# A change to a kernel

A Trainium2 kernel in raw Bass. Each change is traced through the code before it is run; then its result is given, and at the end why.

## The inputs

From the reference program:

~~~python
kernel_name = 'mk_vit_tower_d2_tok_img256_r4_e4b103'
~~~

The reference program's inputs, by name, type and shape:

~~~text
x: float32 [4, 3, 224, 224]
L0_tok_ln1_g: float32 [192]
L0_tok_ln1_b: float32 [192]
L0_tok_W1: float32 [192, 64]
L0_tok_b1: float32 [64]
L0_tok_ln2_g: float32 [64]
L0_tok_ln2_b: float32 [64]
L0_tok_Wp1: float32 [64, 64]
L0_tok_bp1: float32 [64]
L0_tok_lnp_g: float32 [64]
L0_tok_lnp_b: float32 [64]
L0_tok_Wp2: float32 [64, 64]
L0_tok_bp2: float32 [64]
L0_attn_wq: float32 [64, 64]
L0_attn_wk: float32 [64, 64]
L0_attn_wv: float32 [64, 64]
L0_attn_wa: float32 [64, 128]
L0_attn_wg: float32 [64, 64]
L0_attn_wo: float32 [64, 64]
L0_attn_gn_weight: float32 [64]
L0_attn_gn_bias: float32 [64]
L0_attn_bias: float32 [64]
L0_ffn_sW1: float32 [64, 64]
L0_ffn_sb1: float32 [64]
L0_ffn_sW2: float32 [64, 128]
L0_ffn_sb2: float32 [128]
L0_ffn_sW3: float32 [128, 64]
L0_ffn_sb3: float32 [64]
L0_ffn_eW1: float32 [4, 64, 128]
L0_ffn_eb1: float32 [4, 128]
L0_ffn_eW2: float32 [4, 128, 64]
L0_ffn_eb2: float32 [4, 64]
L0_ffn_eW3: float32 [4, 64, 64]
L0_ffn_eb3: float32 [4, 64]
L0_ffn_gW: float32 [64, 4]
L0_ffn_gb: float32 [4]
L1_attn_Q: float32 [8, 32, 64]
L1_attn_K: float32 [8, 32, 64]
L1_attn_VO: float32 [8, 64, 64]
L1_ffn_router_w: float32 [8, 64]
L1_ffn_w1: float32 [8, 64, 64]
L1_ffn_b1: float32 [8, 64]
L1_ffn_w2: float32 [8, 64, 64]
L1_ffn_b2: float32 [8, 64]
~~~

## The kernel

This version passes the check below. Parts that the changes do not touch are left out, as marked.

~~~python
from contextlib import ExitStack
import numpy as np
import concourse.bass as bass
from concourse import mybir
from concourse.alu_op_type import AluOpType as ALU
F32 = mybir.dt.float32
F32R = mybir.dt.float32r
ACT = mybir.ActivationFunctionType
AX = mybir.AxisListType
B, C, IMG, PS = 4, 3, 224, 8
NP = IMG // PS
TOK = NP * NP
HALF = TOK // 2
HCOL = NP // 2
D = 64
FEAT = C * PS * PS
KF = FEAT // 2
REP = 3
EPS = 1e-5
T = 112
NT = TOK // T
HEADS, R = 8, 32
HG = 4
NH = B * HEADS
TURN = 0
LEAD = 15
E0, E1 = 4, 8
GT = 98
NGT = HALF // GT
HROWS = 98
GROUPS = 7
class Tally:
    def __init__(self, start=0):
        self.n, self.reg = start, 0
    def one(self):
        self.n += 1
        return 1
    def now(self):
        return self.reg + self.n
    def next(self):
        return self.reg + self.n + 1
def repeat(engine, start, stop, per, body):
    before = {t: t.n for t in per}
    with engine.Fori(start, stop) as i:
        for t, k in per.items():
            t.reg = (i - start) * k if start else i * k
        body(i)
        for t, k in per.items():
            assert t.n - before[t] == k, (t.n - before[t], k)
    for t, k in per.items():
        t.n, t.reg = before[t] + k * (stop - start), 0
TABLE_A = [("ident", 128), ("center", 128), ("mean", 128), ("w1", 2 * D), ("wp1", 128), ("wp2", 128),
# ... lines 53 to 59 left out
TABLE_B = [("ident", 128), ("center", 128), ("mean", 128), ("router", 2 * E1), ("mw1", E1 * 128),
           ("mw2", E1 * 128), ("mb2", 128), ("sel1", E1 * 128), ("idx1", E1), ("mb1", E1)]
def columns(table):
    at, out = 0, {}
    for name, n in table:
        out[name] = (at, at + n)
        at += n
    return out, at
COLS_A, WIDTH_A = columns(TABLE_A)
COLS_B, WIDTH_B = columns(TABLE_B)
def build(nc, x, table_a, table_b, out):
    ctx = ExitStack()
    with ctx:
        def sem(name):
            return ctx.enter_context(nc.semaphore(name))
        def sb(stack, name, shape, dt=F32):
            return stack.enter_context(nc.sbuf_tensor(name, shape, dt))
        wb = sb(ctx, "wb", [128, WIDTH_B])
        H = sb(ctx, "H", [128, B, HALF])
        xhat = sb(ctx, "xhat", [128, B, HALF])
        eps = sb(ctx, "eps", [128, 1])
        VB = sb(ctx, "VB", [128, HEADS, 2 * D + 2])
        XV = sb(ctx, "XV", [T, B, NT, D])
        reg1 = ExitStack()
        X = sb(reg1, "X", [T, C, PS, IMG])
# ... lines 85 to 103 left out
        QKH = sb(reg1, "QKH", [128, 2, B * 2, TOK], F32R)
        QKL = sb(reg1, "QKL", [128, 2, B * 2, TOK], F32R)
        reg2 = ExitStack()
        wa = sb(reg2, "wa", [128, WIDTH_A])
        sq = sb(reg2, "sq", [128, B, HALF])
        rs = sb(reg2, "rs", [128, B, HALF])
        XF = sb(reg2, "XF", [D, B, TOK])
        reg2.close()
        reg2 = ExitStack()
        Qs = sb(reg2, "Qs", [HROWS, 4, TOK], F32R)
        Ks = sb(reg2, "Ks", [HROWS, 4, TOK], F32R)
        XVs = sb(reg2, "XVs", [T, 4, NT * D])
        VBs = sb(reg2, "VBs", [128, 4, 2 * D + 2])
        PT = sb(reg2, "PT", [T, 2, TOK])
        CT = sb(reg2, "CT", [128, 4 * T])
        mx = sb(reg2, "mx", [T, 2, NT])
        mxf = sb(reg2, "mxf", [T, NT])
        mhl = sb(reg2, "mhl", [T, 2 * NT], F32R)
        mT = sb(reg2, "mT", [2 * NT, T], F32R)
        zi = sb(reg2, "zi", [T, NT])
        part = sb(reg2, "part", [T, 2, NT * D])
        OUT = sb(reg2, "OUT", [T, 2 * B, NT * D])
        reg2.close()
        reg1.close()
        reg1 = ExitStack()
        g1 = sb(reg1, "g1", [128, 2, E1, HALF])
        wT1 = sb(reg1, "wT1", [96, 2, HALF], F32R)
        sel1r = sb(reg1, "sel1r", [96, E1, 128], F32R)
        gate1 = Gate(lambda n, shape, dt=F32: sb(reg1, n, shape, dt), E1)
        sqm = sb(reg1, "sqm", [128, B, HALF])
        rsm = sb(reg1, "rsm", [128, B, HALF])
        OT = sb(reg1, "OT", [T, 2, 4, 128])
        reg1.close()
        row_store = [nc.dram_tensor(f"row_store{n}", (2, TOK), F32, kind="Internal").ap() for n in range(4)]
        P = ctx.enter_context(nc.psum_tensor("P", [128, 8, 512], F32))
        def bank(n, w=HALF):
            return P[:, n, 0:w]
        def A(name, rows=128):
            lo, hi = COLS_A[name]
            return wa[0:rows, lo:hi]
        def Bt(name, rows=128):
            lo, hi = COLS_B[name]
            return wb[0:rows, lo:hi]
        def col(name, n=0, rows=128):
            lo = COLS_A[name][0] + n
            return wa[0:rows, lo:lo + 1]
        def square_buf(S):
            return sqm if S == 5 else sq
        def rstd_buf(S):
            return rsm if S == 5 else rs
        TOK2, POOL3, GATE, MOE0, ATT, MOE1 = range(6)
        pixels_in, wa_in, wb_in = sem("pixels_in"), sem("wa_in"), sem("wb_in")
        xf_in = [sem(f"xf_in{b}") for b in range(B)]
        vec_step, act_step = sem("vec_step"), sem("act_step")
        eps_set, woy_ready, sel0_ready, sel1_ready = sem("eps_set"), sem("woy_ready"), sem("sel0_ready"), sem("sel1_ready")
        stats_ready, sd_ready, xn_ready = sem("stats_ready"), sem("sd_ready"), sem("xn_ready")
        turned, xT_ready, patch_full, t0_done = sem("turned"), sem("xT_ready"), sem("patch_full"), sem("t0_done")
        vo_full, vb_ready = sem("vo_full"), sem("vb_ready")
        centred, squared, var_full, rstd_ready, normed = (sem("centred"), sem("squared"), sem("var_full"),
                                                          sem("rstd_ready"), sem("normed"))
        main_full, t1_ready, silu_ready, h0_ready = sem("main_full"), sem("t1_ready"), sem("silu_ready"), sem("h0_ready")
        h_ready = sem("h_ready")
        logits_full, expo_in, expo_out, gates_ready = (sem("logits_full"), sem("expo_in"), sem("expo_out"),
                                                       sem("gates_ready"))
        hid_full, hid_done = sem("hid_full"), sem("hid_done")
        wbc_full, wbc_done, moe_full = sem("wbc_full"), sem("wbc_done"), sem("moe_full")
        qk_full, qk_hi, qk_lo = sem("qk_full"), sem("qk_hi"), sem("qk_lo")
        xv_full, xv_done, slots_set = sem("xv_full"), sem("xv_done"), sem("slots_set")
        slot_in = [sem(f"slot_in{s}") for s in range(4)]
        value_in = [sem(f"value_in{s}") for s in range(4)]
        mrow_in = [sem(f"mrow_in{s}") for s in range(4)]
        rows_out = sem("rows_out")
        max_full, max_done, mhl_ready = sem("max_full"), sem("max_done"), sem("mhl_ready")
        turn_full, turn_done = sem("turn_full"), sem("turn_done")
        st_full, exp_done, av_done, ctx_done = sem("st_full"), sem("exp_done"), sem("av_done"), sem("ctx_done")
        proj_full, proj_done = sem("proj_full"), sem("proj_done")
        sums, join_full = sem("sums"), sem("join_full")
        out_full, out_copied, stored = sem("out_full"), sem("out_copied"), [sem(f"stored{b}") for b in range(B)]
        block = ctx.enter_context(nc.Block())
        H_AFTER = {GATE: 0, MOE0: B, ATT: 2 * B, MOE1: 3 * B}
        def hid_index():
            index, n = {}, 0
            for b in range(B + 1):
                if b >= 1:
                    for e in range(E0):
                        index["l2", b - 1, e] = n
                        n += 1
                    for h in range(2):
                        index["s2", b - 1, h] = n
                        n += 1
                    index["wT", b - 1] = n
                    n += 1
                if b < B:
                    for e in range(E0):
                        for h in range(2):
# ... lines 199 to 214 left out
        def _(sync):
# ... lines 216 to 225 left out
            def fill_stacks(i, s):
                rows = slice(s * R, (s + 1) * R)
                for dst, src in ((Qs[0:R, s, :], QKH[rows, 0, i, :]), (Qs[R:2 * R, s, :], QKH[rows, 0, i, :]),
                                 (Qs[2 * R:3 * R, s, :], QKL[rows, 0, i, :]),
                                 (Ks[0:R, s, :], QKH[rows, 1, i, :]), (Ks[R:2 * R, s, :], QKL[rows, 1, i, :]),
                                 (Ks[2 * R:3 * R, s, :], QKH[rows, 1, i, :])):
                    sync.dma_start(dst.bitcast(F32), src.bitcast(F32)).then_inc(slot_in[s], 16)
            def fill_values(b, group, s):
                sync.dma_start(XVs[:, s, :], XV[:, b, :, :].rearrange("p t d -> p (t d)")).then_inc(value_in[s], 16)
                sync.dma_start(VBs[:, s, :], VB[:, group * 4 + s, :]).then_inc(value_in[s], 16)
            def rows_to_store(i, s):
                sync.wait_ge(turn_done, 4 * i + s + 1)
                sync.dma_start(row_store[s].rearrange("r (t c) -> (r t) c", c=T), mT[:, :].bitcast(F32)).then_inc(rows_out, 16)
            def rows_to_stack(i, s):
                sync.wait_ge(rows_out, 16 * (4 * i + s) + 16)
                sync.dma_start(Qs[96:98, s, :].bitcast(F32), row_store[s]).then_inc(mrow_in[s], 16)
# ... lines 242 to 244 left out
            for s in range(2):
                rows_to_store(0, s)
                rows_to_stack(0, s)
            def heads(i, b, group):
                for s in range(4):
                    on = (i + (s >= 2), (s + 2) % 4)
                    rows_to_store(*on)
                    sync.wait_ge(st_full, 7 * (4 * i + s) + 7)
                    fill_stacks(i + 1, s)
                    rows_to_stack(*on)
                    sync.wait_ge(proj_full, 4 * i + s + 1)
                    fill_values(b, group, s)
            def image(b):
                heads(2 * b, b, 1)
                heads(2 * b + 1, b + 1, 0)
            repeat(sync, 0, B - 1, {}, image)
            heads(2 * B - 2, B - 1, 1)
# ... lines 262 to 265 left out
            for b in range(B):
                sync.wait_ge(out_copied, 2 * (b + 1))
                for k in range(REP):
                    for h in range(2):
                        for jj in range(4):
                            nct = 4 if jj < 2 else 3
                            dst = rows[b, k, :, :, :][:, h * HCOL + jj:h * HCOL + min(jj + 4 * (nct - 1) + 1, HCOL):4, :]
                            sync.dma_start(dst, OT[jj * NP:(jj + 1) * NP, b % 2, 0:nct, h * D:(h + 1) * D]).then_inc(stored[b], 16)
            for b in range(B):
                sync.wait_ge(stored[b], 16 * REP * 8)
        @block.scalar
        def _(scalar):
            scalar.dma_start(wa[:, :], table_a).then_inc(wa_in, 16)
            steps = Tally()
            def deviations(g, p):
                scalar.wait_ge(stats_ready, g + 1)
                nc.scalar.activation(sd[:, p, :], mv[:, p, :, 1], ACT.Sqrt, bias=eps[0:T, :]).then_inc(sd_ready, 1)
            def turned_patches(g, p):
                scalar.wait_ge(turned, g + 1)
                for k in range(2):
                    nc.scalar.activation(xT[:, p, k, :], P[0:KF, 2 * p + k, 0:4 * T], ACT.Identity,
                                         bias=col("ln1_b", k, KF), scale=col("ln1_g", k, KF)).then_inc(xT_ready, 1)
            def tokens_out(g, p):
                scalar.wait_ge(patch_full, g + 1)
                nc.scalar.activation(
                    state.rearrange("p b (j i) -> p b j i", i=NP)[:, :, bass.ds(2 * g, 2), :].rearrange("p b j i -> p j b i"),
                    P[:, 4 + p, 0:2 * T].rearrange("p (j b i) -> p j b i", j=2, b=B), ACT.Identity,
                    bias=col("b1")).then_inc(t0_done, 1)
# ... lines 294 to 298 left out
            def cycle(g, p):
                deviations(g + 1, 1 - p)
                turned_patches(g, p)
                tokens_out(g - 1, 1 - p)
            def two(i):
                cycle(2 * i + 1, 1)
                cycle(2 * i + 2, 0)
# ... lines 306 to 310 left out
            def norm(S):
                for b in range(B):
                    scalar.wait_ge(centred, 4 * S + b + 1)
                    nc.scalar.activation(square_buf(S)[:, b, :], bank(b), ACT.Square).then_inc(squared, 1)
                for b in range(B):
                    scalar.wait_ge(var_full, 4 * S + b + 1)
                    nc.scalar.activation(rstd_buf(S)[:, b, :], bank(4 + b), ACT.Ln, bias=eps[:, :]).then_inc(act_step, steps.one())
                for b in range(B):
                    scalar.wait_ge(act_step, steps.now() - (B - 1 - b))
                    nc.scalar.activation(rstd_buf(S)[:, b, :], rstd_buf(S)[:, b, :], ACT.Exp, scale=-0.5).then_inc(rstd_ready, 1)
# ... lines 321 to 337 left out
            def exponents(gate, n):
                src, dst = (gate.dif, gate.ex) if n == 0 else (gate.d21, gate.e21)
                nc.scalar.activation(dst, src, ACT.Exp).then_inc(expo_out, 1)
            def hidden(key, dst, func, bias=None, rows=128, width=HALF):
                k = HID[key]
                scalar.wait_ge(hid_full, k + 1)
                nc.scalar.activation(dst, P[0:rows, k % 4, 0:width], func, **({} if bias is None else dict(bias=bias)))\
                  .then_inc(hid_done, 1)
            for b in range(B + 1):
# ... lines 347 to 358 left out
                if b < B:
                    for e in range(E0):
                        for h in range(2):
                            hidden(("l1", b, e, h), h1[:, e, h, :], ACT.Relu, col("eb1", e))
                            if b == 0 and e == 0 and h == 0:
                                scalar.wait_ge(expo_in, 1)
                                exponents(gate0, 0)
                    hidden(("s1", b), s1[:, :], ACT.Relu, col("sb1"))
            norm(ATT)
            for b in range(B):
# ... lines 369 to 373 left out
                scalar.wait_ge(xv_full, b + 1)
                nc.scalar.activation(XV[:, b, :, 0:D - 1], P[0:T, 4 + b, 0:NT * D].rearrange("p (t d) -> p t d", d=D)[:, :, 0:D - 1],
                                     ACT.Copy).then_inc(xv_done, 1)
            scalar.wait_ge(slots_set, 1)
            def exp_tile(k, p, first):
                scalar.wait_ge(st_full, k + 1)
                if not first:
                    scalar.wait_ge(av_done, k - 1)
                nc.scalar.activation(PT[:, p, :].rearrange("p (c n) -> p c n", c=2), P[0:T, 2 + 2 * p:4 + 2 * p, 0:HALF],
                                     ACT.Exp, scale=float(D) ** -0.5).then_inc(exp_done, 1)
            def context_out(n, first):
                scalar.wait_ge(av_done, 7 * n + 7)
                if not first:
                    scalar.wait_ge(proj_full, n)
                nc.scalar.activation(CT[:, :], P[:, 6, 0:4 * T], ACT.Copy).then_inc(ctx_done, 1)
            def four_heads(i, first=False):
                for s in range(4):
                    for u in range(NT):
                        n, step = 4 * i + s, 7 * s + u
                        exp_tile(7 * n + u, step % 2, first and step < 2)
                        if u == 0 and not (first and s == 0):
                            context_out(n - 1, first and s == 1)
            four_heads(0, True)
            repeat(scalar, 1, 8, {}, four_heads)
            context_out(NH - 1, False)
            norm(MOE1)
            scalar.wait_ge(expo_in, 3)
            exponents(gate1, 0)
            for b in range(B + 1):
                if b >= 1:
                    hidden(("wT1", b - 1), wT1[:, (b - 1) % 2, :], ACT.Copy, rows=96)
                if b < B:
                    if b >= 2:
                        scalar.wait_ge(moe_full, B + b - 1)
                    for e in range(E1):
                        hidden(("g1", b, e), g1[:, b % 2, e, :], ACT.Gelu, Bt("mb1")[:, e:e + 1])
            for b in range(B):
                scalar.wait_ge(out_full, b + 1)
                if b >= 2:
                    scalar.wait_ge(stored[b - 2], 16 * REP * 8)
                nc.scalar.activation(OT[:, b % 2, 0:3, :], P[0:T, 4 + b % 2, 0:3 * 128].rearrange("p (c n) -> p c n", c=3),
                                     ACT.Copy).then_inc(out_copied, 1)
                nc.scalar.activation(OT[0:56, b % 2, 3, :], P[0:56, 4 + b % 2, 3 * 128:4 * 128], ACT.Copy).then_inc(out_copied, 1)
        @block.gpsimd
        def _(pool):
            def heads(i, first=False):
                for s in range(1, 4):
                    pool.wait_ge(proj_done, 4 * i + s + 1)
                    if not (first and s == 1):
                        pool.wait_ge(sums, 3 * i + s - 1)
                    nc.gpsimd.tensor_tensor(OUT[:, i, :], OUT[:, i, :], part[:, s % 2, :], ALU.add).then_inc(sums, 1)
            heads(0, True)
            repeat(pool, 1, 2 * B, {}, heads)
        @block.tensor
        def _(pe):
            def mm(dst, lhsT, rhs, start=True, stop=True, **more):
                return nc.tensor.matmul(dst, lhsT, rhs, start=start, stop=stop, **more)
            pe.wait_ge(wa_in, 16)
            for h in range(2):
                last = mm(P[h * D:(h + 1) * D, 7, 0:HEADS * D], A("fold", D), A("vo", D))
            last.then_inc(vo_full, 1)
            def turn(g, p):
                pe.wait_ge(xn_ready, g + 1)
                for q in range(4):
                    for k in range(2):
                        last = nc.tensor.transpose(P[0:KF, 2 * p + k, q * T:(q + 1) * T], xn[:, p, q, k * KF:(k + 1) * KF],
                                                   A("ident", T)[:, 0:T])
                last.then_inc(turned, 1)
            def project(g, p):
                pe.wait_ge(xT_ready, 2 * g + 2)
                w1 = A("w1", KF).rearrange("p (k d) -> p k d", k=2)
                for k in range(2):
                    for h in range(2):
                        last = mm(P[h * D:(h + 1) * D, 4 + p, 0:2 * T], w1[:, k, :], xT[:, p, k, 2 * T * h:2 * T * (h + 1)],
                                  k == 0, k == 1)
                last.then_inc(patch_full, 1)
            turn(0, 0)
            def two(i):
                turn(2 * i + 1, 1)
                project(2 * i, 0)
                turn(2 * i + 2, 0)
                project(2 * i + 1, 1)
            repeat(pe, 0, 3, {}, two)
            project(6, 0)
            def norm(S, src, source, count):
                for b in range(B):
                    pe.wait_ge(source, count(b))
                    mm(bank(b), Bt("center"), src[:, b, :]).then_inc(centred, 1)
                for b in range(B):
                    pe.wait_ge(squared, 4 * S + b + 1)
                    mm(bank(4 + b), Bt("mean"), square_buf(S)[:, b, :]).then_inc(var_full, 1)
            pe.wait_ge(wb_in, 16)
            pe.wait_ge(vb_ready, 1)
# ... lines 467 to 483 left out
            def logits(weights, E, S):
                pe.wait_ge(normed, 4 * S + B)
                for b in range(B):
                    for ct in range(NGT):
                        at = (b * NGT + ct) * 2 * E
                        last = mm(P[0:GT, 4, at:at + 2 * E], xhat[:, b, ct * GT:(ct + 1) * GT], weights)
                last.then_inc(logits_full, 1)
            def bank_of(key, first):
                k = HID[key]
                if k - 4 >= first:
                    pe.wait_ge(hid_done, k - 3)
                return k % 4
            def gate_rows(key, wsp, b, first):
                n = bank_of(key, first)
                for ct in range(NGT):
                    last = nc.tensor.transpose(P[0:96, n, ct * GT:(ct + 1) * GT], wsp[:, b * NGT + ct, :].bitcast(F32),
                                               Bt("ident", GT)[:, 0:GT])
                last.then_inc(hid_full, 1)
            ew1 = A("ew1").rearrange("p (e h n) -> p e h n", e=E0, h=2)
# ... lines 503 to 505 left out
            def first_layer(b):
                for e in range(E0):
                    for h in range(2):
                        mm(bank(bank_of(("l1", b, e, h), 0)), ew1[:, e, h, :], xhat[:, b, :]).then_inc(hid_full, 1)
                mm(bank(bank_of(("s1", b), 0)), A("sw1"), xhat[:, b, :]).then_inc(hid_full, 1)
            def broadcast_gate(sel, rows, n):
                if n >= 2:
                    pe.wait_ge(wbc_done, n - 1)
                mm(bank(5 + n % 2), sel, rows).then_inc(wbc_full, 1)
            logits(A("gw"), E0, MOE0)
            first_layer(0)
            for b in range(B):
# ... lines 518 to 536 left out
                if b >= 1:
                    pe.wait_ge(h_ready, B + b)
                mm(bank(7), A("eb3", 96), wT0[:, :].bitcast(F32), True, False, skip_group_check=True)
                for h in range(2):
                    mm(P[h * D:(h + 1) * D, 7, 0:HALF], A("sw3"), s2[:, h, :], False, False, skip_group_check=True)
                for e in range(E0):
                    if e + 2 < E0:
                        broadcast_gate(sel0r[:, e + 2, :], wT0[:, :], E0 * b + e + 2)
                    pe.wait_ge(wbc_done, E0 * b + e + 1)
                    last = mm(bank(7), ew3[:, e, :], h2[:, e, :], False, e == E0 - 1, skip_group_check=True)
                last.then_inc(moe_full, 1)
            norm(ATT, H, h_ready, lambda b: B + b + 1)
            qk = A("qk").rearrange("p (q g h n) -> p q g h n", q=2, g=2, h=2)
            for b in range(B):
                pe.wait_ge(normed, 4 * ATT + b + 1)
                for k in range(8):
                    if 8 * b + k >= 4:
                        pe.wait_ge(qk_lo, 8 * b + k - 3)
                    elif b == 0:
                        pe.wait_ge(normed, 4 * ATT + B)
                    mm(bank(k % 4), qk[:, k // 4, k // 2 % 2, k % 2, :], xhat[:, b, :]).then_inc(qk_full, 1)
                pe.wait_ge(xf_in[b], 32)
                for t in range(NT):
                    last = nc.tensor.transpose(P[0:T, 4 + b, t * D:(t + 1) * D], XF[:, b, t * T:(t + 1) * T],
                                               A("ident", D)[:, 0:D])
                last.then_inc(xv_full, 1)
            pe.wait_ge(xv_done, B)
            pe.wait_ge(qk_lo, 8 * B)
            def max_tile(i, s, t, c, first=False):
                if t == 0 and c == 0:
                    pe.wait_ge(slot_in[s], 96 * (i + 1))
                if not first:
                    pe.wait_ge(max_done, 14 * (4 * i + s) + 2 * t + c - 1)
                mm(P[0:T, c, 0:HALF], Qs[0:96, s, t * T:(t + 1) * T], Ks[0:96, s, c * HALF:(c + 1) * HALF]).then_inc(max_full, 1)
            def max_turn(i, s):
                pe.wait_ge(mhl_ready, 4 * i + s + 1)
                nc.tensor.transpose(P[0:2 * NT, 0, 0:T], mhl[:, :].bitcast(F32), Bt("ident", T)[:, 0:T]).then_inc(turn_full, 1)
            def score_tile(i, s, u, p, first):
                k = 7 * (4 * i + s) + u
                if u == 0:
                    pe.wait_ge(mrow_in[s], 16 * (i + 1))
                if not first:
                    pe.wait_ge(exp_done, k - 1)
                for c in range(2):
                    last = mm(P[0:T, 2 + 2 * p + c, 0:HALF], Ks[:, s, u * T:(u + 1) * T], Qs[:, s, c * HALF:(c + 1) * HALF])
                last.then_inc(st_full, 1)
            def context_tile(i, s, u, p, first):
                n = 4 * i + s
                if u == 0:
                    pe.wait_ge(value_in[s], 32 * (i + 1))
                    if not first:
                        pe.wait_ge(ctx_done, n)
                pe.wait_ge(exp_done, 7 * n + u + 1)
                tiles = PT[:, p, :].rearrange("p (t c) -> p t c", c=T)
                xv = XVs[:, s, u * D:(u + 1) * D]
                mm(P[0:D, 6, 0:4 * T], xv, tiles[:, 0:7:2, :], u == 0, u == NT - 1)
                mm(P[D:128, 6, 0:3 * T], xv, tiles[:, 1:6:2, :], u == 0, u == NT - 1).then_inc(av_done, 1)
            def head_out(i, s, first):
                n = 4 * i + s
                pe.wait_ge(ctx_done, n + 1)
                if not first:
                    pe.wait_ge(proj_done, n)
                for k in range(4):
                    w = 2 * D + 2 if k < 3 else D + 1
                    last = mm(P[0:T, 7, k * 130:k * 130 + w], CT[:, k * T:(k + 1) * T], VBs[:, s, 0:w])
                last.then_inc(proj_full, 1)
            def four_heads(i, first=False, final=False):
                for s in range(4):
                    for u in range(NT):
                        step = 7 * s + u
                        ahead = step + LEAD
                        more = not (final and ahead >= 28)
                        tile = (i + ahead // 28, ahead // 7 % 4, ahead % 7)
                        score_tile(i, s, u, step % 2, first and step < 2)
                        if u == TURN and not (final and s == 3):
                            pe.wait_ge(max_done, 14 * (4 * i + s) + 2 * (TURN + LEAD) - 1 if more else 14 * NH - 1)
                            max_turn(i + (s == 3), (s + 1) % 4)
                            pe.wait_ge(turn_done, 4 * i + s + 2)
                        if more:
                            max_tile(*tile, 0)
                        if not (first and step == 0):
                            before = step - 1
                            context_tile(i if before >= 0 else i - 1, before // 7 % 4, before % 7, before % 2,
                                         first and before < 7)
                        if u == 2 and not (first and s == 0):
                            head_out(i if s else i - 1, (s - 1) % 4, first and s == 1)
                        if more:
                            max_tile(*tile, 1)
            for j in range(LEAD):
                if j == 8:
                    pe.wait_ge(max_done, 2 * j - 1)
                    max_turn(0, 0)
                    pe.wait_ge(turn_done, 1)
                for c in range(2):
                    max_tile(0, j // 7, j % 7, c, j == 0)
            four_heads(0, first=True)
            repeat(pe, 1, 7, {}, four_heads)
            four_heads(7, final=True)
            context_tile(7, 3, 6, 1, False)
            head_out(7, 3, False)
            pe.wait_ge(sums, 3 * 2 * B)
            ident = Bt("ident", T)
            for b in range(B):
                for t in range(NT):
                    lo, hi = t * T, (t + 1) * T
                    pieces = []
                    if lo < HALF:
                        pieces.append((0, lo, min(hi, HALF), 0))
                    if hi > HALF:
                        pieces.append((1, max(lo, HALF) - HALF, hi - HALF, max(lo, HALF) - lo))
                    for h, c0, c1, skip in pieces:
                        for group in range(2):
                            last = mm(P[h * D:(h + 1) * D, b, c0:c1], OUT[:, 2 * b + group, t * D:(t + 1) * D],
                                      ident[:, skip:skip + c1 - c0], group == 0, group == 1)
                last.then_inc(join_full, 1)
            norm(MOE1, H, h_ready, lambda b: 2 * B + b + 1)
            logits(Bt("router"), E1, MOE1)
            mw1 = Bt("mw1").rearrange("p (e n) -> p e n", e=E1)
            mw2 = Bt("mw2").rearrange("p (e n) -> p e n", e=E1)
            def hidden_layer(b):
                for e in range(E1):
                    mm(bank(bank_of(("g1", b, e), HID1)), mw1[:, e, :], xhat[:, b, :]).then_inc(hid_full, 1)
            hidden_layer(0)
            for b in range(B):
# ... lines 661 to 671 left out
                if b >= 1:
                    pe.wait_ge(h_ready, 3 * B + b)
                mm(bank(7), Bt("mb2", 96), rows.bitcast(F32), True, False)
                for e in range(E1):
                    if e + 2 < E1:
                        broadcast_gate(sel1r[:, e + 2, :], rows, at + e + 2)
                    pe.wait_ge(wbc_done, at + e + 1)
                    last = mm(bank(7), mw2[:, e, :], g1[:, b % 2, e, :], False, e == E1 - 1)
                last.then_inc(moe_full, 1)
            for b in range(B):
# ... lines 682 to 686 left out
                for ct in range(4):
                    w = T if ct < 3 else HALF - 3 * T
                    last = nc.tensor.transpose(P[0:w, 4 + b % 2, ct * 128:(ct + 1) * 128], H[:, b, ct * T:ct * T + w],
                                               Bt("ident"))
                last.then_inc(out_full, 1)
        @block.vector
        def _(vector):
            steps = Tally()
            def own():
                vector.wait_ge(vec_step, steps.now())
# ... lines 697 to 699 left out
            def pixels(g, q):
                return X.rearrange("p c r w -> p (c r) w")[:, :, bass.ds((q // 2 * HCOL + 2 * g + q % 2) * PS, PS)]
            def stats(g, p):
                for q in range(4):
                    nc.vector.bn_stats(bst[:, p, q, :], pixels(g, q)).then_inc(vec_step, steps.one())
            def moments(g, p):
                for q in range(4):
                    last = nc.vector.bn_aggr(mv[:, p, q, :], bst[:, p, q, :])
                last.then_inc(stats_ready, 1)
            def apply(g, p):
                vector.wait_ge(sd_ready, g + 1)
                nc.vector.reciprocal(ri[:, p, :], sd[:, p, :]).then_inc(vec_step, steps.one())
                own()
                for q in range(4):
                    last = nc.vector.tensor_scalar(xn[:, p, q, :].rearrange("p (r w) -> p r w", w=PS), pixels(g, q),
                                                   mv[:, p, q, 0:1], ri[:, p, q:q + 1], ALU.subtract, ALU.mult)
                last.then_inc(xn_ready, 1)
            vector.wait_ge(pixels_in, 16 * B)
# ... lines 718 to 723 left out
            def cycle(g, p):
                stats(g + 1, 1 - p)
                apply(g, p)
                moments(g + 1, 1 - p)
            def two(i):
                cycle(2 * i + 1, 1)
                cycle(2 * i + 2, 0)
# ... lines 731 to 739 left out
            last.then_inc(vb_ready, 1)
            nc.vector.tensor_scalar(ycol[:, :], col("gn_w"), 0.0, col("gn_b"), ALU.mult, ALU.add).then_inc(vec_step, steps.one())
            own()
            nc.vector.tensor_scalar(woy[:, :], A("wo"), ycol[:, :], None, ALU.mult).then_inc(woy_ready, 1)
            nc.vector.tensor_copy(sel0r[:, :, :], A("sel0", 96).rearrange("p (e n) -> p e n", e=E0)).then_inc(sel0_ready, 1)
            def norm(S):
                for b in range(B):
                    vector.wait_ge(rstd_ready, 4 * S + b + 1)
                    ins = nc.vector.tensor_tensor(xhat[:, b, :], bank(b), rstd_buf(S)[:, b, :], ALU.mult)
                    if S == TOK2:
                        ins.then_inc(vec_step, steps.one())
                        own()
                        ins = nc.vector.tensor_scalar(xhat[:, b, :], xhat[:, b, :], col("ln2_g"), col("ln2_b"), ALU.mult, ALU.add)
                    ins.then_inc(normed, 1)
# ... lines 754 to 761 left out
            def tt(o, a, b_, op):
                nc.vector.tensor_tensor(o, a, b_, op).then_inc(vec_step, steps.one())
                own()
            def reduce(o, a, op):
                nc.vector.tensor_reduce(o, a, AX.X, op).then_inc(vec_step, steps.one())
                own()
            def gating(gate, E, bias, idx, pair_softmax, asked):
                N = B * NGT * 2
                wide = [GT, N, E]
                def over(r):
                    return r.unsqueeze(2).broadcast_to(wide)
                vector.wait_ge(logits_full, asked["logits"])
# ... lines 774 to 777 left out
                reduce(gate.m[:, :], lg, ALU.max)
                nc.vector.tensor_tensor(gate.dif, lg, over(gate.m[:, :]), ALU.subtract).then_inc(expo_in, 1)
                vector.wait_ge(expo_out, asked["exp"])
                reduce(gate.m[:, :], gate.ex, ALU.add)
                nc.vector.reciprocal(gate.m[:, :], gate.m[:, :]).then_inc(vec_step, steps.one())
                own()
                tt(gate.p[:, :, :], gate.ex, over(gate.m[:, :]), ALU.mult)
                best = [gate.v1[:, :], gate.v2[:, :]]
                chosen = [gate.s1[:, :, :], gate.s2[:, :, :]]
                probs = gate.p[:, :, :]
                for r, s in zip(best, chosen):
                    reduce(r, probs, ALU.max)
                    tt(s, probs, over(r), ALU.is_equal)
                    tt(s, s, idx.unsqueeze(1).broadcast_to(wide), ALU.mult)
                    reduce(gate.m[:, :], s, ALU.max)
                    tt(s, s, over(gate.m[:, :]), ALU.is_equal)
                    if r is best[0]:
                        nc.vector.scalar_tensor_tensor(gate.a[:, :, :], s, -2.0, probs, ALU.mult, ALU.add)\
                          .then_inc(vec_step, steps.one())
                        own()
                        probs = gate.a[:, :, :]
                if pair_softmax:
                    nc.vector.tensor_tensor(gate.d21, gate.v2[:, :], gate.v1[:, :], ALU.subtract).then_inc(expo_in, 1)
                    vector.wait_ge(expo_out, asked["exp"] + 1)
                    nc.vector.tensor_scalar(gate.m[:, :], gate.e21, 1.0, None, ALU.add).then_inc(vec_step, steps.one())
                    own()
                    nc.vector.reciprocal(gate.v1[:, :], gate.m[:, :]).then_inc(vec_step, steps.one())
                    own()
                    tt(gate.v2[:, :], gate.e21, gate.v1[:, :], ALU.mult)
                else:
                    tt(gate.m[:, :], gate.v1[:, :], gate.v2[:, :], ALU.add)
                    nc.vector.tensor_scalar(gate.m[:, :], gate.m[:, :], 1e-12, None, ALU.max).then_inc(vec_step, steps.one())
                    own()
                    nc.vector.reciprocal(gate.m[:, :], gate.m[:, :]).then_inc(vec_step, steps.one())
                    own()
                    tt(gate.v1[:, :], gate.v1[:, :], gate.m[:, :], ALU.mult)
                    tt(gate.v2[:, :], gate.v2[:, :], gate.m[:, :], ALU.mult)
                tt(gate.s1[:, :, :], gate.s1[:, :, :], over(gate.v1[:, :]), ALU.mult)
                tt(gate.s2[:, :, :], gate.s2[:, :, :], over(gate.v2[:, :]), ALU.mult)
                tt(gate.p[:, :, :], gate.s1[:, :, :], gate.s2[:, :, :], ALU.add)
                w = gate.p.rearrange("p (n h) e -> p n (h e)", h=2)
                hi, lo = gate.wsp[:, :, 0:2 * E], gate.wsp[:, :, 32:32 + 2 * E]
# ... lines 820 to 823 left out
            own()
            gating(gate0, E0, A("gb", GT)[:, 0:E0], A("idx0", GT), True, {"logits": 1, "exp": 1})
            def times_gate(n, buf):
                vector.wait_ge(wbc_full, n + 1)
                nc.vector.tensor_tensor(buf, bank(5 + n % 2), buf, ALU.mult).then_inc(wbc_done, 1)
            for b in range(B):
                for e in range(E0):
                    times_gate(E0 * b + e, h2[:, e, :])
                vector.wait_ge(moe_full, b + 1)
                nc.vector.scalar_tensor_tensor(H[:, b, :], bank(7), col("sb3"), H[:, b, :], ALU.add, ALU.add)\
                  .then_inc(h_ready, 1)
            norm(ATT)
# ... lines 836 to 838 left out
                vector.wait_ge(qk_hi, n + 1)
                nc.vector.tensor_tensor(QKL[cols], bank(k % 4), QKH[cols].bitcast(F32), ALU.subtract).then_inc(qk_lo, 1)
            vector.wait_ge(xv_done, B)
            nc.vector.memset(P[D:128, 6, 3 * T:4 * T], 0.0)
            nc.vector.memset(Ks[96:98, :, :].bitcast(F32), 1.0).then_inc(slots_set, 1)
            def row_max(i, s, t, c):
                vector.wait_ge(max_full, 14 * (4 * i + s) + 2 * t + c + 1)
                nc.vector.tensor_reduce(mx[:, c, t:t + 1], bank(c)[0:T, :], AX.X, ALU.max).then_inc(max_done, 1)
            def minus_max(i, s):
                vector.wait_ge(max_done, 14 * (4 * i + s) + 14)
                nc.vector.tensor_tensor(mxf[:, :], mx[:, 0, :], mx[:, 1, :], ALU.max).then_inc(vec_step, steps.one())
                own()
                nc.vector.tensor_scalar(mhl[:, 0:NT], mxf[:, :], -1.0, None, ALU.mult).then_inc(vec_step, steps.one())
                own()
                nc.vector.scalar_tensor_tensor(mhl[:, NT:2 * NT], mxf[:, :], -1.0, mhl[:, 0:NT].bitcast(F32),
                                               ALU.mult, ALU.subtract).then_inc(mhl_ready, 1)
            def max_rows(i, s):
                vector.wait_ge(turn_full, 4 * i + s + 1)
                nc.vector.tensor_copy(mT[:, :], P[0:2 * NT, 0, 0:T]).then_inc(turn_done, 1)
            def divide(i, s):
                n = 4 * i + s
                vector.wait_ge(proj_full, n + 1)
                got = P[0:T, 7, 0:NT * (D + 1)].rearrange("p (t d) -> p t d", d=D + 1)
                nc.vector.reciprocal(zi[:, :], got[:, :, D]).then_inc(vec_step, steps.one())
                own()
                over = zi[:, :].unsqueeze(2).broadcast_to([T, NT, D])
                dst = OUT[:, i, :] if s == 0 else part[:, s % 2, :]
                if s == 3:
                    vector.wait_ge(sums, 3 * i + 1)
                elif s and not (isinstance(i, int) and i == 0):
                    vector.wait_ge(sums, 3 * i - (s == 2))
                nc.vector.tensor_tensor(dst.rearrange("p (t d) -> p t d", d=D), got[:, :, 0:D], over, ALU.mult)\
                  .then_inc(proj_done, 1)
            def four_heads(i, first=False, final=False):
                for s in range(4):
                    for u in range(NT):
                        ahead = 7 * s + u + LEAD
                        more = not (final and ahead >= 28)
                        tile = (i + ahead // 28, ahead // 7 % 4, ahead % 7)
                        if u == TURN and not (final and s == 3):
                            max_rows(i + (s == 3), (s + 1) % 4)
                        if more:
                            row_max(*tile, 0)
                        if u == 3 and not (first and s == 0):
                            divide(i if s else i - 1, (s - 1) % 4)
                        if more:
                            row_max(*tile, 1)
                            if ahead % 7 == 6:
                                minus_max(i + ahead // 28, ahead // 7 % 4)
            for j in range(LEAD):
                if j in (7, 14):
                    minus_max(0, j // 7 - 1)
                if j == 8:
                    max_rows(0, 0)
                for c in range(2):
                    row_max(0, j // 7, j % 7, c)
            four_heads(0, first=True)
            repeat(vector, 1, 7, {steps: 4 * 3}, four_heads)
            four_heads(7, final=True)
            divide(7, 3)
            for b in range(B):
                vector.wait_ge(join_full, b + 1)
                nc.vector.tensor_tensor(H[:, b, :], bank(b), H[:, b, :], ALU.add).then_inc(h_ready, 1)
            nc.vector.tensor_copy(sel1r[:, :, :], Bt("sel1", 96).rearrange("p (e n) -> p e n", e=E1)).then_inc(sel1_ready, 1)
            nc.vector.memset(gate1.wsp[:, :, :].bitcast(F32), 0.0).then_inc(vec_step, steps.one())
            own()
            norm(MOE1)
            gating(gate1, E1, None, Bt("idx1", GT), False, {"logits": 2, "exp": 3})
            for b in range(B):
                for e in range(E1):
                    times_gate(B * E0 + E1 * b + e, g1[:, b % 2, e, :])
                vector.wait_ge(moe_full, B + b + 1)
                tt(xhat[:, b, :], bank(7), xhat[:, b, :], ALU.add)
                nc.vector.tensor_tensor(H[:, b, :], xhat[:, b, :], H[:, b, :], ALU.add).then_inc(h_ready, 1)
class Gate:
    def __init__(self, tile, E):
        N = B * NGT * 2
        wide = {n: tile(f"gate{E}_{n}", [GT, N, E]) for n in ("a", "dif", "ex", "p", "s1", "s2")}
        flat = {n: tile(f"gate{E}_{n}", [GT, N]) for n in ("m", "v1", "v2", "d21", "e21")}
        self.a, self.p, self.s1, self.s2 = wide["a"], wide["p"], wide["s1"], wide["s2"]
        self.dif, self.ex = wide["dif"][:, :, :], wide["ex"][:, :, :]
        self.m, self.v1, self.v2 = flat["m"], flat["v1"], flat["v2"]
        self.d21, self.e21 = flat["d21"][:, :], flat["e21"][:, :]
        self.wsp = tile(f"gate{E}_wsp", [GT, B * NGT, 96], F32R)
def kernel(**inputs):
    import concourse.bacc as bacc
# ... lines 925 to 930 left out
    def table(cols, width, blocks):
        t = np.zeros((128, width), np.float32)
        for name, value in blocks.items():
            lo, hi = cols[name]
            t[0:value.shape[0], lo:hi] = value.reshape(value.shape[0], hi - lo)
        return t
    def diag(w):
        m = np.zeros((128, 2 * w.shape[1]), np.float32)
        m[0:D, 0:w.shape[1]] = w
        m[D:128, w.shape[1]:] = w
        return m
    def side(w):
        m = np.zeros((128, 2, w.shape[1]), np.float32)
        m[0:D, 0] = w
        m[D:128, 1] = w
        return m
    def twice(v):
        return np.concatenate([v, v]).reshape(128, 1)
    def features(v):
        v = v.reshape(PS * PS, C, -1).transpose(1, 0, 2).reshape(2, KF, -1)
        return v.transpose(1, 0, 2)
    def selectors(E):
        m = np.zeros((96, E, 128), np.float32)
        for e in range(E):
            for h in range(2):
                m[h * E + e, e, h * D:(h + 1) * D] = 1
                m[32 + h * E + e, e, h * D:(h + 1) * D] = 1
        return m
    def gate_biases(v):
        E = v.shape[0]
        m = np.zeros((96, 128), np.float32)
        for h in range(2):
            for r in (0, 32):
                m[r + h * E:r + (h + 1) * E, h * D:(h + 1) * D] = v
        return m
# ... lines 966 to 972 left out
    qk = np.stack([np.stack([side(w[4 * g:4 * g + 4].reshape(4 * R, D).T) for g in range(2)], 1)
                   for w in (a["L1_attn_Q"], a["L1_attn_K"])], 1)
    common = {"ident": eye, "center": diag(np.eye(D, dtype=np.float32) - ones), "mean": diag(ones)}
    table_a = table(COLS_A, WIDTH_A, common | {
        "w1": features(tok["W1"]), "wp1": diag(tok["Wp1"]), "wp2": diag(tok["Wp2"]),
# ... lines 978 to 981 left out
        "sel0": selectors(E0), "gb": np.tile(moe0["gb"], (128, 2)),
        "idx0": np.tile(np.arange(E0, 0, -1, dtype=np.float32), (128, 1)),
# ... lines 984 to 990 left out
    table_b = table(COLS_B, WIDTH_B, common | {
        "router": diag(moe1["router_w"].T), "mw1": np.stack([diag(moe1["w1"][e]) for e in range(E1)], 1),
        "mw2": np.stack([diag(moe1["w2"][e]) for e in range(E1)], 1), "mb2": gate_biases(moe1["b2"]),
        "sel1": selectors(E1), "idx1": np.tile(np.arange(E1, 0, -1, dtype=np.float32), (128, 1)),
# ... lines 995 to 997 left out
    aps = [nc.dram_tensor(n, v.shape, F32, kind="ExternalInput").ap() for n, v in arrays.items()]
    result = nc.dram_tensor("out", (B, REP * TOK, D), F32, kind="ExternalOutput").ap()
# ... lines 1000 to 1003 left out
~~~

## The check

Each version is built for the chip and then run in the instruction-level simulator with its race detector on. The run must end, and the outputs must be finite and agree with the reference within bounds. A version can fail by a data race, a semaphore race, a deadlock, NaN or inf, wrong values, a read of memory that it has not written, or a refusal by the build. The simulator fills memory that was never written with NaN and refuses most reads of bytes that still belong to an earlier tile.

## Change 1, to the kernel above

~~~diff
--- before.py
+++ after.py
@@ -22,7 +22,7 @@
 HEADS, R = 8, 32
 HG = 4
 NH = B * HEADS
-TURN = 0
+TURN = 1
 LEAD = 15
 E0, E1 = 4, 8
 GT = 98
@@ -121,7 +121,8 @@
         mhl = sb(reg2, "mhl", [T, 2 * NT], F32R)
         mT = sb(reg2, "mT", [2 * NT, T], F32R)
         zi = sb(reg2, "zi", [T, NT])
-        part = sb(reg2, "part", [T, 2, NT * D])
+        part = sb(reg2, "part", [T, 3, NT * D])
+        acc = sb(reg2, "acc", [T, 2, NT * D])
         OUT = sb(reg2, "OUT", [T, 2 * B, NT * D])
         reg2.close()
         reg1.close()
@@ -177,7 +178,7 @@
         turn_full, turn_done = sem("turn_full"), sem("turn_done")
         st_full, exp_done, av_done, ctx_done = sem("st_full"), sem("exp_done"), sem("av_done"), sem("ctx_done")
         proj_full, proj_done = sem("proj_full"), sem("proj_done")
-        sums, join_full = sem("sums"), sem("join_full")
+        sums, grouped, join_full = sem("sums"), sem("grouped"), sem("join_full")
         out_full, out_copied, stored = sem("out_full"), sem("out_copied"), [sem(f"stored{b}") for b in range(B)]
         block = ctx.enter_context(nc.Block())
         H_AFTER = {GATE: 0, MOE0: B, ATT: 2 * B, MOE1: 3 * B}
@@ -416,13 +417,12 @@
                 nc.scalar.activation(OT[0:56, b % 2, 3, :], P[0:56, 4 + b % 2, 3 * 128:4 * 128], ACT.Copy).then_inc(out_copied, 1)
         @block.gpsimd
         def _(pool):
-            def heads(i, first=False):
-                for s in range(1, 4):
+            def heads(i):
+                for s in (1, 2):
                     pool.wait_ge(proj_done, 4 * i + s + 1)
-                    if not (first and s == 1):
-                        pool.wait_ge(sums, 3 * i + s - 1)
-                    nc.gpsimd.tensor_tensor(OUT[:, i, :], OUT[:, i, :], part[:, s % 2, :], ALU.add).then_inc(sums, 1)
-            heads(0, True)
+                    nc.gpsimd.tensor_tensor(acc[:, s - 1, :], acc[:, 0, :] if s == 2 else part[:, 0, :],
+                                                  part[:, s, :], ALU.add).then_inc(sums, 1)
+            heads(0)
             repeat(pool, 1, 2 * B, {}, heads)
         @block.tensor
         def _(pe):
@@ -570,7 +570,7 @@
                 mm(P[0:T, c, 0:HALF], Qs[0:96, s, t * T:(t + 1) * T], Ks[0:96, s, c * HALF:(c + 1) * HALF]).then_inc(max_full, 1)
             def max_turn(i, s):
                 pe.wait_ge(mhl_ready, 4 * i + s + 1)
-                nc.tensor.transpose(P[0:2 * NT, 0, 0:T], mhl[:, :].bitcast(F32), Bt("ident", T)[:, 0:T]).then_inc(turn_full, 1)
+                nc.tensor.transpose(P[0:2 * NT, 7, 0:T], mhl[:, :].bitcast(F32), Bt("ident", T)[:, 0:T]).then_inc(turn_full, 1)
             def score_tile(i, s, u, p, first):
                 k = 7 * (4 * i + s) + u
                 if u == 0:
@@ -596,6 +596,8 @@
                 pe.wait_ge(ctx_done, n + 1)
                 if not first:
                     pe.wait_ge(proj_done, n)
+                if not (isinstance(n, int) and n > NH - 3):
+                    pe.wait_ge(turn_done, n + 3)
                 for k in range(4):
                     w = 2 * D + 2 if k < 3 else D + 1
                     last = mm(P[0:T, 7, k * 130:k * 130 + w], CT[:, k * T:(k + 1) * T], VBs[:, s, 0:w])
@@ -608,12 +610,12 @@
                         more = not (final and ahead >= 28)
                         tile = (i + ahead // 28, ahead // 7 % 4, ahead % 7)
                         score_tile(i, s, u, step % 2, first and step < 2)
-                        if u == TURN and not (final and s == 3):
-                            pe.wait_ge(max_done, 14 * (4 * i + s) + 2 * (TURN + LEAD) - 1 if more else 14 * NH - 1)
-                            max_turn(i + (s == 3), (s + 1) % 4)
-                            pe.wait_ge(turn_done, 4 * i + s + 2)
                         if more:
                             max_tile(*tile, 0)
+                        if u == TURN and not (final and s == 3):
+                            if not (first and s < 2):
+                                pe.wait_ge(proj_done, 4 * i + s - 1)
+                            max_turn(i + (s == 3), (s + 1) % 4)
                         if not (first and step == 0):
                             before = step - 1
                             context_tile(i if before >= 0 else i - 1, before // 7 % 4, before % 7, before % 2,
@@ -624,9 +626,7 @@
                             max_tile(*tile, 1)
             for j in range(LEAD):
                 if j == 8:
-                    pe.wait_ge(max_done, 2 * j - 1)
                     max_turn(0, 0)
-                    pe.wait_ge(turn_done, 1)
                 for c in range(2):
                     max_tile(0, j // 7, j % 7, c, j == 0)
             four_heads(0, first=True)
@@ -634,7 +634,7 @@
             four_heads(7, final=True)
             context_tile(7, 3, 6, 1, False)
             head_out(7, 3, False)
-            pe.wait_ge(sums, 3 * 2 * B)
+            pe.wait_ge(grouped, 2 * B)
             ident = Bt("ident", T)
             for b in range(B):
                 for t in range(NT):
@@ -854,7 +854,7 @@
                                                ALU.mult, ALU.subtract).then_inc(mhl_ready, 1)
             def max_rows(i, s):
                 vector.wait_ge(turn_full, 4 * i + s + 1)
-                nc.vector.tensor_copy(mT[:, :], P[0:2 * NT, 0, 0:T]).then_inc(turn_done, 1)
+                nc.vector.tensor_copy(mT[:, :], P[0:2 * NT, 7, 0:T]).then_inc(turn_done, 1)
             def divide(i, s):
                 n = 4 * i + s
                 vector.wait_ge(proj_full, n + 1)
@@ -862,25 +862,28 @@
                 nc.vector.reciprocal(zi[:, :], got[:, :, D]).then_inc(vec_step, steps.one())
                 own()
                 over = zi[:, :].unsqueeze(2).broadcast_to([T, NT, D])
-                dst = OUT[:, i, :] if s == 0 else part[:, s % 2, :]
                 if s == 3:
-                    vector.wait_ge(sums, 3 * i + 1)
-                elif s and not (isinstance(i, int) and i == 0):
-                    vector.wait_ge(sums, 3 * i - (s == 2))
-                nc.vector.tensor_tensor(dst.rearrange("p (t d) -> p t d", d=D), got[:, :, 0:D], over, ALU.mult)\
-                  .then_inc(proj_done, 1)
+                    vector.wait_ge(sums, 2 * i + 1)
+                nc.vector.tensor_tensor(part[:, s % 3, :].rearrange("p (t d) -> p t d", d=D), got[:, :, 0:D], over,
+                                        ALU.mult).then_inc(proj_done, 1)
+            def group_sum(i):
+                vector.wait_ge(sums, 2 * i + 2)
+                vector.wait_ge(proj_done, 4 * i + 4)
+                nc.vector.tensor_tensor(OUT[:, i, :], acc[:, 1, :], part[:, 0, :], ALU.add).then_inc(grouped, 1)
             def four_heads(i, first=False, final=False):
                 for s in range(4):
                     for u in range(NT):
                         ahead = 7 * s + u + LEAD
                         more = not (final and ahead >= 28)
                         tile = (i + ahead // 28, ahead // 7 % 4, ahead % 7)
+                        if more:
+                            row_max(*tile, 0)
                         if u == TURN and not (final and s == 3):
                             max_rows(i + (s == 3), (s + 1) % 4)
-                        if more:
-                            row_max(*tile, 0)
                         if u == 3 and not (first and s == 0):
                             divide(i if s else i - 1, (s - 1) % 4)
+                        if u == 4 and s == 0 and not first:
+                            group_sum(i - 1)
                         if more:
                             row_max(*tile, 1)
                             if ahead % 7 == 6:
@@ -896,6 +899,7 @@
             repeat(vector, 1, 7, {steps: 4 * 3}, four_heads)
             four_heads(7, final=True)
             divide(7, 3)
+            group_sum(7)
             for b in range(B):
                 vector.wait_ge(join_full, b + 1)
                 nc.vector.tensor_tensor(H[:, b, :], bank(b), H[:, b, :], ALU.add).then_inc(h_ready, 1)
~~~

### Trace

1. Hunks in order.
- `TURN` 0 → 1.
- `part` gets 3 slots; new `acc` [T, 2, 448] F32 in `reg2`.
- New semaphore `grouped`.
- Pool: s in (1, 2) only; `acc[:, 0]` = part 0 + part 1, `acc[:, 1]` = `acc[:, 0]` + part 2. The wait on `sums` is gone.
- `max_turn` writes PSUM bank 7 instead of 0.
- `head_out` also waits `turn_done` at n + 3, except for n > 29.
- PE `four_heads`: the turn moves behind `max_tile(*tile, 0)`, waits `proj_done`, and loses its `max_done` and `turn_done` waits. The lead-in loses both waits too.
- PE waits `grouped` at 8 before the join.
- Vector: `max_rows` reads bank 7; `divide` writes `part[:, s % 3]`; new `group_sum`; new order; final `group_sum(7)`.

2. Space. Growth is 1792 B (`part`) plus 3584 B (`acc`), 5376 B in all. Printed buffers outside the regions: `wb` 14464, `H` 6272, `xhat` 6272, `VB` 4160, `XV` 7168, `eps` 4, so 38340. `QKH` + `QKL` are 100352. The second `reg2`: 25088 (`Qs`, `Ks`) + 7168 + 2080 + 6272 + 1792 + 5376 + 3584 + 14336 + about 616 = 66312. The sum is about 205004 B against about 212800 B. `X` cannot also be live there, because the passing version would then already exceed the limit. Lines 85 to 103 are left out, so the total is not exact, but the printed part fits.

3. Bank 7: can a turn overwrite a projection still being read? In head n (u = 1) the turn waits `proj_done` at n - 1, which is `divide(n-2)`. `head_out(n-1)` is issued later, at u = 2. For n = 2 the wait is 1, for n = 16 it is 15, for n = 30 it is 29. For n = 0 and 1 no projection has been issued. Closed by `pe.wait_ge(proj_done, 4 * i + s - 1)`.

4. Can a projection overwrite the transposed maxima? `head_out(n-1)` waits `turn_done` at n + 2, which is the copy for head n + 1. n' = 0 waits 3, n' = 15 waits 18, n' = 29 waits 32, the last value reached (32 turns). n' = 30 and 31 have no new turn in front of them. PE writes and Vector reads of bank 7 therefore do not meet.

5. Does a turn overwrite the preceding turn before `max_rows` has read it, now that the wait on `turn_done` is gone? The turn for head 1 waits `mhl_ready` at 2, from `minus_max(0, 1)` at j = 14, behind `max_rows(0, 0)` at j = 8 on Vector. The Trainium skill page on the PSUM calls the VectorE queue strict FIFO, and `minus_max` has `own()` waits in it. In steady state `minus_max` for m + 1 comes at head m - 1, u = 5, and `max_rows` for m at head m - 1, u = 1. The same order protects `mhl`, since `max_rows` has already waited `turn_full`. The chain covers every turn.

6. First use of bank 7 at j = 8: the earlier occupant is the XF transpose of image 3. `pe.wait_ge(xv_done, B)` covers ScalarE's read of it.

7. Banks 0 and 1: tile m waits `max_done` at m - 1, so the reader of tile m - 2 has finished. The removed `max_done` wait served only the turn in bank 0, which is no longer there.

8. `mT`: is the DMA out of it done before the next copy? PE `score_tile` of head n waits `mrow_in` for head n at u = 0, and that DMA followed the wait on `rows_out`. The turn for n + 1 comes behind it and `max_rows` behind the turn. The order holds.

9. Deadlock? In the lead-in, Vector posts `minus_max(0, 0)` before `row_max` of j = 7; PE at j = 8 needs only that. In head n, PE issues `max_tile` c = 0 and then the turn; Vector takes them in the same order. `head_out` at u = 2 needs `max_rows` at u = 1. Sync in iteration n waits `turn_done` at n + 3, reached at PE head n + 1, u = 1, while the fill for head n + 4 is needed only at head n + 1, u = 6. No cycle appears.

10. `part` slots. `divide(i, 3)` rewrites slot 0 after `sums` 2i + 1, when Pool has read it. `divide(i+1, 0)` follows `group_sum(i)` on Vector. Slot 1 in the next group follows the same `sums` 2i + 1 wait, and slot 2 follows `group_sum(i)`'s wait at 2i + 2. For i = 0 the values are 1 and 2, for i = 7 they are 15 and 16; Pool makes 16 increments in all.

11. `group_sum`: `acc[:, 1]` is covered by `sums` 2i + 2, and `part[:, 0]` by `proj_done` 4i + 4, a wait for Vector's own write. `acc[:, 1]` is rewritten only after `proj_done` 4(i+1) + 3, behind `group_sum(i)`. Calls for 0 to 6 plus 7 give `grouped` = 8 = 2 * B. `OUT` is fully written before the join.

12. Pool's own chain. At s = 1 it writes `acc[:, 0, :]` and increments `sums` to 2i + 1. At s = 2 it reads `acc[:, 0, :]`. Which wait stands between them? Only `pool.wait_ge(proj_done, 4 * i + s + 1)`, i.e. 3 for i = 0, 19 for i = 4, 31 for i = 7. That value comes from `divide(i, 2)`.

13. Could `divide(i, 2)` imply that the Pool add has finished? Its only wait on `sums` is under `if s == 3:`; s = 2 waits just `proj_full` and its own reciprocal. `proj_full` comes from PE, whose waits are `ctx_done`, `proj_done` and `turn_done`, none fed by Pool at this point. The first `sums` wait of the group is in `divide(i, 3)`, which produces `proj_done` 4i + 4, one later than Pool asks for. No path leads from the completion of the first add to the second add's read. The removed code had `pool.wait_ge(sums, 3 * i + s - 1)` for exactly this dependency.

14. Does Pool's queue order close it? The Trainium skill's GPSIMD page says completion gates only what waits on the semaphore and does not hold back the next Pool instruction. Its measured stale read concerns partitions of different cores; here each core reads its own 16 partitions, so hardware may well return the right bytes. That does not create a completion order, though. The kernel itself waits on every comparable same-engine read after write: `own()` on Vector, `act_step` on ScalarE, `proj_done` in `group_sum`. A detector that goes by semaphores has nothing between this write and read of `acc[:, 0, :]`.

15. Weighing: the bank 7 move, the slots, the counts and the end of the loops close. The unordered Pool read of `acc[:, 0, :]` remains; it exists from i = 0 on every schedule, with values probably still right. The forecast is a data race report at the second Pool add of group 0. The remaining doubt is whether the detector takes same-core Pool order as enough.

Verdict before the run: it fails with a data race (chance of passing: 14 in 100).

### Result

The version failed with a data race.

~~~text
RaceCondition: Single-core race (core 0)
READ(acc) without proper synchronization with prior op WRITE(acc) which is Pool instruction #6, but this READ is only synchronized with Pool instructions through #4.
Prior Instruction I-1467 :  PL TensorTensor wait:S[proj_done]>=2 out=[dt.float32@acc_set:[[896, 112], [1, 448]]] in=[dt.float32@part_set:[[1344, 112], [1, 448]], dt.float32@part_set+448:[[1344, 112], [1, 448]]] op=AluOpType.add  update:S[sums]++1
Current Instruction I-1469 :  PL TensorTensor wait:S[proj_done]>=3 out=[dt.float32@acc_set+448:[[896, 112], [1, 448]]] in=[dt.float32@acc_set:[[896, 112], [1, 448]], dt.float32@part_set+896:[[1344, 112], [1, 448]]] op=AluOpType.add  update:S[sums]++1
~~~

## Trying a fix

Steps 12 to 14 found it. The message names Pool #6, the group 0 add at `proj_done` 2 that writes `acc[:, 0, :]`; the reading add at `proj_done` 3 is synchronized only through Pool #4. The repair must restore a `sums` wait, now 2i + 1.

~~~diff
--- before.py
+++ after.py
@@ -421,4 +421,6 @@
                 for s in (1, 2):
                     pool.wait_ge(proj_done, 4 * i + s + 1)
+                    if s == 2:
+                        pool.wait_ge(sums, 2 * i + 1)
                     nc.gpsimd.tensor_tensor(acc[:, s - 1, :], acc[:, 0, :] if s == 2 else part[:, 0, :],
                                                   part[:, s, :], ALU.add).then_inc(sums, 1)
~~~

The second add now starts after the first has completed: `sums` 1 for i = 0, 15 for i = 7. The first add's own increment supplies that count, so no cycle arises. Across groups, `group_sum(i)` waits `sums` 2i + 2 before Vector posts the `proj_done` that lets Pool rewrite `acc`. The remaining risk is a second fault hidden behind the first, in the bank 7 move or in space resting on left-out lines; recounted, both look sound. Chance of passing: 88 in 100.

The patched version passed the check.

The pass confirms that the missing order between the two Pool adds was the fault the check reported, and that no second fault that the check can find was hidden behind it. The patch cures it with the first add's own increment. It gives up only the freedom of a group's second add to start before its first has completed. The bank 7 move and the new slots stay, though no run tested either alone; the patched version was not run on a chip.

## Why change 1 failed

The rule fits the message: a Pool read needs a wait or an explicit drain that covers the completion of the earlier Pool write, and queue order does not count. Before the change, `pool.wait_ge(sums, 3 * i + s - 1)` gave the chain through `OUT` that order.

On a chip (not run), both operands of `acc` start at partition 0 and span 112 partitions, so each core reads back only what it wrote. The GPSIMD page describes stale reads where a different core wrote, so likely only the checker objects.

The trace in hindsight. The forecast was right. Steps 12 and 13 decided it: they set the second add's wait against `divide(0, 2)` and found no `sums` wait before `divide(i, 3)`. Step 2 left its total open because lines are left out; the build reached the simulator, so space is settled. Step 14's claim about "every comparable same-engine read after write" rests partly on left-out lines. Step 15's doubt whether same-core Pool order is enough for the detector is settled: it is not. The patched version passed with the bank 7 move, the `part` slots and the `grouped` counts unchanged, which supports steps 3 to 11.

To carry over. When a change rewrites a chain of Pool adds and drops its self-wait, check that each Pool instruction reading an earlier Pool result has a wait that covers the completion of that write, or an explicit drain of Pool in between. The write's own increment is the plainest such wait; a wait on another engine's semaphore serves only if the counted increment itself follows that completion.
